# A change to a kernel

A Trainium2 kernel in raw Bass. Each change is traced through the code before it is run; then its result is given, and at the end why.

## The inputs

From the reference program:

~~~python
kernel_name = 'mk_seq_postln_d2_jaxref_r8_59ee39'
~~~

The reference program's inputs, by name, type and shape:

~~~text
L0_attn_x: float32 [16, 256, 256]
L0_attn_W_in: float32 [256, 1312]
L0_attn_A_log: float32 [64]
L0_attn_dt_bias: float32 [64]
L0_attn_B_norm_bias: float32 [1, 64]
L0_attn_C_norm_bias: float32 [1, 64]
L0_attn_W_out: float32 [512, 256]
L0_ffn_wq_gate: int32 [704, 256]
L0_ffn_s_gate: float32 [704]
L0_ffn_wq_up: int32 [704, 256]
L0_ffn_s_up: float32 [704]
L0_ffn_wq_down: int32 [256, 704]
L0_ffn_s_down: float32 [256]
L1_attn_w_qkv: float32 [768, 256]
L1_attn_w_swiglu: float32 [2048, 256]
L1_attn_w_out: float32 [256, 1024]
L1_ffn_W_up: float32 [16, 448, 256]
L1_ffn_W_gate: float32 [16, 448, 256]
L1_ffn_W_down: float32 [16, 256, 448]
L1_ffn_gate_inp: float32 [16, 256]
~~~

## The kernel

This version passes the check below. Parts that the changes do not touch are left out, as marked.

~~~python
from contextlib import ExitStack
import numpy as np
import concourse.bass as bass
from concourse import mybir
F32 = mybir.dt.float32
BF16 = mybir.dt.bfloat16
I32 = mybir.dt.int32
U32 = mybir.dt.uint32
ALU = mybir.AluOpType
ACT = mybir.ActivationFunctionType
AX_X = mybir.AxisListType.X
P = 128
T = 256
NT = T // P
D = 256
# ... lines 16 to 21 left out
LV = 7
# ... lines 23 to 26 left out
NE = 16
TOPK = 4
EH = 448
EC = 112
EJ = EH // EC
WP = 6
UN = 16
# ... lines 34 to 48 left out
LEVELS = (0, 6, 1, 5, 2, 4, 3)
# ... lines 50 to 87 left out
class Signal:
    def __init__(self, sem, per):
        self.sem, self.per = sem, per
    def at(self, s, k=None):
        return s * self.per + (self.per if k is None else k)
    def before(self, s):
        return s * self.per
def later(s, n=1):
    return not isinstance(s, int) or s >= n
class Carrier:
    def __init__(self, eng, sem):
        self.eng, self.sem = eng, sem
# ... lines 100 to 103 left out
        self.eng, self.sem, self.per, self.k, self.s = eng, sem, per, 0, 0
# ... lines 105 to 118 left out
    return a.broadcast_to(shape)
ORDER = {
    "SP": ("CE C7 A0 N0 A2 WL.0 WL.1 AR C9 WL.2 WL.3 WL.4 WL.5 CF"),
# ... lines 122 to 129 stand in the diff
           "AY.4 AU.7 B5.3 AY.5 B5.4 G4.0+ A4.6 B5.5 AY.6 B5.6 A4.7 AY.7 B5.7 G4.1+ G4.2+ A5 B6 WL.5 B6L A6"),
}
SHIFT_OF = {"N": 1, "W": 0, "G": 0, "F": 0, "A": 0, "B": -1, "C": -2, "D": -3}
def run_skewed(eng, order, nseq, pieces):
    def one_round(i):
        for entry in order.split():
# ... lines 136 to 138 left out
            if not isinstance(i, int) or 0 <= s < nseq:
                pieces[whole](s, *([int(k)] if k else []))
    first, end = 3, max(3, nseq - 1)
# ... lines 142 to 146 left out
    for i in range(end, nseq + 3):
# ... lines 148 to 153 left out
def build(nc, ins, out):
    nseq = ins["x"].shape[0] // T
    ntok = nseq * T
# ... lines 157 to 164 left out
    assert nseq == NE
    xg_dram = nc.dram_tensor("xg_dram", [NT * P, DI], F32).ap()
    with ExitStack() as whole:
# ... lines 168 to 174 left out
        w_all = nc.alloc_sbuf_tensor_at("w_all", [P, NE, WU + WD], BF16, offset=w_start)
        layers_block(nc, ins, nseq, cap, ntile, ident, waited, small, base, table, meta_dram, x3_dram, sums_dram, split_ug, split_dn, xg_dram,
# ... lines 177 to 179 left out
        combine_block(nc, nseq, waited, sums_dram, out)
# ... lines 181 to 196 left out
def layers_block(nc, ins, nseq, cap, ntile, ident, waited, small, base, table, meta_dram, x3_dram, sums_dram, split_ug, split_dn, xg_dram,
                 w_all, weights_in, w_start):
    with ExitStack() as ctx:
        def sb(name, shape, dt=F32):
            return ctx.enter_context(nc.sbuf_tensor(name, shape, dt))
        def sig(name, per):
            return Signal(ctx.enter_context(nc.semaphore(name)), per)
# ... lines 204 to 208 left out
        xT = sb("xT", [P, DC, T])
# ... lines 210 to 258 left out
        x1 = sb("x1", [P, NT, D])
# ... lines 260 to 269 left out
        x1T = sb("x1T", [P, DC, T])
        sg = sb("sg", [P, 2, T])
        hT = sb("hT", [P, SJ, T])
        x2 = sb("x2", [P, NT, D])
        yc = sb("yc", [P, NT, D])
        w_route = sb("w_route", [P, DC, NE])
        x_row = sb("x_row", [P, NT, D])
        power = sb("power", [P, 4])
# ... lines 278 to 283 stand in the diff
        x3 = sb("x3", [P, NT, D])
        x3T = sb("x3T", [P, DC, T])
        x3_parts = sb("x3_parts", [P, NT, 2, D], BF16)
        logits = sb("logits", [P, NT, NE])
# ... lines 288 to 302 left out
        nothing = sb("nothing", [P, NT * D])
# ... lines 304 to 309 left out
        tri = r1[:, 0, :]
        passed = r1[:, 1, 0:ntile]
# ... lines 312 to 327 left out
                   (w_sw[:, :, :], ins["w_sw"].rearrange("(c p) n -> p c n", p=P)),
                   (w_so[:, :, :], ins["w_so"].rearrange("(c p) n -> p c n", p=P)),
                   (w_route[:, :, :], ins["w_route"].rearrange("(c p) n -> p c n", p=P))]
        first_loaded = sig("first_loaded", 16 * len(loads_first))
        setup_loaded = sig("setup_loaded", 16 * len(loads))
        weights_loaded = sig("weights_loaded", 16 * len(loads_b))
        dequantised = sig("dequantised", 6)
        setup_done = sig("setup_done", 1)
        padding_in = sig("padding_in", 16)
        nothing_set = sig("nothing_set", 2)
        sums_cleared = sig("sums_cleared", 16 * 2)
        padding_stored = sig("padding_stored", 16 * (NE + 1))
        a_exp = sig("a_exp", 1)
        xT_in = sig("xT_in", 16)
        x_row_in = sig("x_row_in", 16)
        rest_projected = sig("rest_projected", NT)
        x_projected = sig("x_projected", NT)
        z_projected = sig("z_projected", NT)
# ... lines 346 to 376 left out
        yn_ready = sig("yn_ready", NT)
        yn_transposed = sig("yn_transposed", NT)
        ynT_ready = sig("ynT_ready", NT)
# ... lines 380 to 385 stand in the diff
        pool_b = sig("pool_b", 4)
        dve_g = sig("dve_g", DVE_G)
        dve_a = sig("dve_a", DVE_A)
# ... lines 389 to 394 left out
        x2_ready = sig("x2_ready", NT)
# ... lines 396 to 409 left out
        x3_ready = sig("x3_ready", NT)
# ... lines 411 to 419 left out
        x3_stored = sig("x3_stored", 16 * 3)
# ... lines 421 to 431 left out
        def _(sp):
            sp_carrier = Carrier(sp, waited)
            def load_x(s):
                if later(s):
                    sp.wait_ge(z_projected.sem, z_projected.before(s))
                sp.dma_start(xT[:, :, :], ins["xT"].rearrange("(c p) t -> p c t", p=P)[:, :, bass.ds(s * T, T)]
                             ).then_inc(xT_in.sem, 16)
            def load_rows(s):
                if later(s):
                    sp.wait_ge(x1_ready.sem, x1_ready.before(s))
                sp.dma_start(x_row[:, :, :], ins["x"][bass.ds(s * T, T), :].rearrange("(t p) d -> p t d", p=P)
# ... lines 443 to 446 left out
            def load_rest(s):
                if not isinstance(s, int) or s > 0:
                    return
                for to, src in loads_b:
                    sp.dma_start(to, src).then_inc(weights_loaded.sem, 16)
                sp.dma_start(padding[:, :, :], ins["empty"]).then_inc(padding_in.sem, 16)
                sp.wait_ge(nothing_set.sem, nothing_set.at(0))
                for sums in sums_dram:
                    sp.dma_start(sums[nseq * T:nseq * T + P, :], nothing[:, 0:D]).then_inc(sums_cleared.sem, 16)
                sp.wait_ge(padding_in.sem, padding_in.at(0))
                for e in range(NE + 1):
                    sp.dma_start(meta_dram[e * cap:(e + 1) * cap, :].rearrange("(p i) w -> p i w", p=P),
                                 padding[:, :, :]).then_inc(padding_stored.sem, 16)
            def store_x3(s):
                sp.wait_ge(x3_ready.sem, x3_ready.at(s))
                sp.dma_start(sums_dram[0][bass.ds(s * T, T), :].rearrange("(t p) d -> p t d", p=P), x3[:, :, :]
                             ).then_inc(x3_stored.sem, 16)
                sp.dma_start(sums_dram[1][bass.ds(s * T, T), :].rearrange("(t p) d -> p t d", p=P),
                             nothing[:, :].rearrange("p (t d) -> p t d", d=D)).then_inc(x3_stored.sem, 16)
            def store_parts(s):
                sp.wait_ge(x3_split.sem, x3_split.at(s))
                sp.dma_start(x3_dram[bass.ds(s * T, T), :].rearrange("(t p) d -> p t d", p=P),
                             x3_parts[:, :, :, :].rearrange("p t h d -> p t (h d)")).then_inc(x3_stored.sem, 16)
            def load_piece(e, k):
                rows, width, a, cols = weight_piece(k)
                to = w_stage[0:rows, k % 2, 0:width]
                if k < 2 * DC:
                    src = ins["w_ug"][bass.ds(e, 1), a * P:(a + 1) * P, cols].rearrange("e p n -> p (e n)")
                else:
                    to = to.rearrange("p (j d) -> p j d", d=D)
                    src = ins["w_dn"][bass.ds(e, 1)].rearrange("e (j p) d -> p (e j) d", p=EC)[:, a, :]
                sp.dma_start(to, src).then_inc(piece_in[k % 2].sem, 16)
# ... lines 479 to 492 left out
            def store_xg(s):
                sp.wait_ge(xg_ready.sem, xg_ready.at(s))
                sp_carrier.take()
                if later(s):
                    for part in xgs_in:
                        sp.wait_ge(part.sem, part.before(s))
# ... lines 499 to 501 left out
            for to, src in loads_first:
                sp.dma_start(to, src).then_inc(first_loaded.sem, 16)
            for to, src in loads:
                sp.dma_start(to, src).then_inc(setup_loaded.sem, 16)
            def load_first(s):
                if isinstance(s, int) and s == nseq - 2:
                    for n in range(2):
                        sp.wait_ge(piece_stored[n].sem, piece_stored[n].at(NE - 1))
                    sp.wait_ge(x1_ready.sem, x1_ready.at(nseq - 1))
                    for e in range(EARLY_A):
                        load_weights(sp, e, w_all, weights_in, split_ug, split_dn)
            def load_second(s):
                if isinstance(s, int) and s == nseq - 2:
                    sp.wait_ge(yc_ready.sem, yc_ready.at(nseq - 1))
                    for e in range(EARLY_A, EARLY_B):
                        load_weights(sp, e, w_all, weights_in, split_ug, split_dn)
            run_skewed(sp, ORDER["SP"], nseq, {"CE": load_first, "CF": load_second, "A2": store_xg, "N0": lambda s: None if isinstance(s, int) and s == 0 else load_x(s), "AR": load_rest, "A0": load_rows, "C7": store_x3, "C9": store_parts, "WL": store_piece})
            for n in range(2):
                sp.wait_ge(piece_stored[n].sem, piece_stored[n].at(NE - 1))
            sp.wait_ge(sums_cleared.sem, sums_cleared.at(0))
            sp.wait_ge(x3_stored.sem, x3_stored.at(nseq - 1))
        @block.tensor
        def _(pe):
            mm = nc.tensor.matmul
            pe_carrier = Carrier(pe, waited)
            def project(t, first, width, bank, done):
                for c in range(DC):
                    last = mm(pa[:, bank + t, 0:width], xT[:, c, t * P:(t + 1) * P],
                              w_in[:, c, first:first + width], start=c == 0, stop=c == DC - 1)
                last.then_inc(done.sem, 1)
            def g1(s):
# ... lines 533 to 535 left out
                if later(s):
                    pe.wait_ge(masked_ready.sem, masked_ready.before(s))
                    pe.wait_ge(cb_copied.sem, cb_copied.before(s))
# ... lines 539 to 543 left out
            def f3(s, t):
                if later(s):
                    pe.wait_ge(norm1[0].sem, norm1[0].before(s))
# ... lines 547 to 577 left out
            def a3_late(s):
# ... lines 579 to 594 left out
            def a5(s, t):
# ... lines 596 to 607 left out
            def transposes(rows, ready, done, s, bank=0):
                pe.wait_ge(ready.sem, ready.at(s))
                for c in range(DC):
                    for t in range(NT):
                        last = nc.tensor.transpose(pb[:, bank, c * T + t * P:c * T + (t + 1) * P],
                                                   rows[:, t, c * P:(c + 1) * P], ident)
                last.then_inc(done.sem, 1)
            def b1_first(s):
                transposes(x1, x1_ready, rows_transposed, s)
            def b1(s, j):
                if j == 0:
                    if isinstance(s, int) and s == 0:
                        pe.wait_ge(dequantised.sem, dequantised.at(0))
                        pe.wait_ge(weights_loaded.sem, weights_loaded.at(0))
                    pe.wait_ge(columns_ready.sem, columns_ready.at(s, 1))
                rows = min(P, FH - j * P)
                if j >= 2:
                    pe.wait_ge(ffn_h.sem, ffn_h.at(s, j - 1))
                for w, weight in enumerate((w_gate, w_up)):
                    for c in range(DC):
                        last = mm(pb[0:rows, 1 + j % 2, w * T:(w + 1) * T], weight[:, c, j * P:j * P + rows],
                                  x1T[:, c, :], start=c == 0, stop=c == DC - 1)
                last.then_inc(ffn_projected.sem, 1)
            def b2(s, t):
                if t == 0:
                    if later(s):
                        pe.wait_ge(meta_ready.sem, meta_ready.before(s))
# ... lines 635 to 643 left out
            def b3_first(s):
                transposes(x2n, x2n_ready, rows_transposed, s)
            def b3(s, t):
# ... lines 647 to 669 left out
            def b5(s, j):
# ... lines 671 to 674 left out
                for w in range(2):
                    for c in range(DC):
                        o = (1 - w) * SH + j * P
                        last = mm(pb[:, 1 + j % 2, w * T:(w + 1) * T], w_sw[:, c, o:o + P], x1T[:, c, :],
# ... lines 679 to 687 left out
            def c7(s):
                transposes(x3, x3_ready, x3_transposed, s, 3)
# ... lines 690 to 705 left out
            run_skewed(pe, ORDER["PE"], nseq, {
                "G1": g1, "G2": g2, "F3": f3, "A2": a2, "A2L": a2_late, "A3": a3, "A3L": a3_late, "A4": a4, "A5": a5, "A6": a6,
                "B1T": b1_first, "B1": b1, "B2": b2, "B3T": b3_first, "B3": b3, "B3V": b3_v, "B4": b4, "B5T": b5_first,
                "B5": b5, "B6": b6, "C7": c7, "C7L": c7_late, "C8": c8})
# ... lines 710 to 714 left out
        def _(act):
            act_f = nc.scalar.activation
            act.wait_ge(first_loaded.sem, first_loaded.at(0))
            act_f(neg_a[:, :], neg_a[:, :], ACT.Exp).then_inc(a_exp.sem, 1)
            def g1(s):
                for t in range(NT):
                    act.wait_ge(rest_projected.sem, rest_projected.at(s, t + 1))
                    act_f(rest[:, t, :], pa[:, 2 + t, 0:REST], ACT.Copy).then_inc(rest_copied.sem, 1)
            def g2(s):
                act.wait_ge(v_ready.sem, v_ready.at(s))
                act_f(eu[:, :, :], vl[:, :, :], ACT.Exp).then_inc(eu_ready.sem, 1)
            def g3(s):
                act.wait_ge(w_ready.sem, w_ready.at(s))
                act_f(lnw[:, :, :], vl[:, :, 0:H], ACT.Ln).then_inc(ln_ready.sem, 1)
            def g4(s):
                if later(s):
                    act.wait_ge(y_added.sem, y_added.at(s - 1, 1))
                for t in range(NT):
                    act.wait_ge(x_projected.sem, x_projected.at(s, t + 1))
                    act_f(xs[:, t, :], pa[:, 2 + t, :], ACT.Silu).then_inc(xs_ready.sem, 1)
            def f3(s):
                for t in range(NT):
                    act.wait_ge(z_projected.sem, z_projected.at(s, t + 1))
                    act_f(zs[:, t, :], pa[:, t, :], ACT.Silu).then_inc(zs_ready.sem, 1)
            def a2(s):
                act.wait_ge(steps_ready.sem, steps_ready.at(s))
                act_f(alpha[:, :, :], d_a[:, :, :], ACT.Exp).then_inc(alpha_ready.sem, 1)
            def a2_sin(s):
                act.wait_ge(ang_ready.sem, ang_ready.at(s))
                act_f(cs[:, :, :, :], ang[:, :, :, :], ACT.Sin).then_inc(sin_ready.sem, 1)
            def a2_late(s):
                act.wait_ge(decay_sums.sem, decay_sums.at(s))
                act_f(decay[:, :, :, :].rearrange("p k t h -> p (k t h)"),
                      pa[:, 0:2, :].rearrange("p b n -> p (b n)"), ACT.Exp)
                act_f(from_first[:, :, :], pa[:, 0:2, :].rearrange("p b (k t h) -> p (b k) t h", t=NT, h=H)[:, 0:LV, 0, :],
                      ACT.Exp).then_inc(decay_ready.sem, 1)
            def a3(s):
                act.wait_ge(bc_transposed.sem, bc_transposed.at(s))
                act_f(bcT[:, :, :, :].rearrange("n t m l -> n (t m l)"), pa[0:N, 3, :], ACT.Copy
                      ).then_inc(bcT_ready.sem, 1)
            def a3_late(s):
                act.wait_ge(cb_ready.sem, cb_ready.at(s))
                act_f(cb_cross[:, :], pa[:, 3, 0:P], ACT.Copy).then_inc(cb_copied.sem, 1)
            def a5(s):
                act.wait_ge(y_added.sem, y_added.at(s))
                for t in range(NT):
                    act_f(sq_a[:, :], y[:, t, :], ACT.Square, accum_out=yss[:, t:t + 1]).then_inc(yss_ready.sem, 1)
                    act.wait_ge(yss_ready.sem, yss_ready.at(s, t + 1))
            def a5_late(s):
                for t in range(NT):
                    act.wait_ge(yn_transposed.sem, yn_transposed.at(s, t + 1))
                    act_f(ynT[:, t, :, :].rearrange("p c l -> p (c l)"), pa[:, t, :], ACT.Copy
# ... lines 767 to 772 stand in the diff
            def b1_first(s):
                transposed(rows_transposed, columns_ready, s, k=1)
            def b1(s, j):
                rows = min(P, FH - j * P)
# ... lines 777 to 779 left out
                act_f(sg[0:rows, j % 2, :], pb[0:rows, 1 + j % 2, 0:T], ACT.Silu,
                      scale=s_gu[0:rows, 0, j:j + 1]).then_inc(ffn_silu.sem, 1)
            def b3_first(s):
                transposed(rows_transposed, columns_ready, s, k=2)
            def b3(s):
                for t in range(NT):
                    act.wait_ge(qk_projected.sem, qk_projected.at(s, t + 1))
                    for m in range(2):
                        act_f(sq_b[:, :], pb[:, 1 + t, m * D:(m + 1) * D], ACT.Square,
                              accum_out=qk_ss[:, t, m:m + 1]).then_inc(qk_ss_ready.sem, 1)
                        act.wait_ge(qk_ss_ready.sem, qk_ss_ready.at(s, 2 * t + m + 1))
            def b3_late(s):
                act.wait_ge(qk_rms_ready.sem, qk_rms_ready.at(s))
                for t in range(NT):
                    act_f(wv[:, t, 0, :], pb[:, 1 + t, D:2 * D], ACT.Exp, scale=qk_ss[:, t, 1:2]
                          ).then_inc(kq_exp.sem, 1)
                for t in range(NT):
                    act_f(eq[:, t, :], pb[:, 1 + t, 0:D], ACT.Exp, scale=qk_ss[:, t, 0:1]).then_inc(kq_exp.sem, 1)
            def b5_first(s):
                transposed(rows_transposed, columns_ready, s, k=3)
            def b5(s, j):
# ... lines 801 to 803 left out
                act_f(sg[:, j % 2, :], pb[:, 1 + j % 2, 0:T], ACT.Silu).then_inc(sw_silu.sem, 1)
            def c7(s):
                transposed(x3_transposed, x3T_ready, s, x3T, 3)
            def c7_late(s):
                act.wait_ge(logits_done.sem, logits_done.at(s))
                act_f(logits[:, :, :].rearrange("p t e -> p (t e)"), pb[:, 3, 0:NT * NE], ACT.Copy
                      ).then_inc(logits_copied.sem, 1)
            def c8(s):
                act.wait_ge(choice_ready.sem, choice_ready.at(s, 1))
                act_f(ez[:, :, :], ez[:, :, :], ACT.Exp).then_inc(top_exp.sem, 1)
            def high(e, k):
# ... lines 815 to 817 left out
                    act.wait_ge(piece_stored[k % 2].sem, piece_stored[k % 2].at(e, 16 * (k // 2)))
                elif later(e):
                    act.wait_ge(piece_stored[k % 2].sem, piece_stored[k % 2].before(e))
                act_f(w_parts[0:rows, k % 2, 0, 0:width], w_stage[0:rows, k % 2, 0:width], ACT.Copy
# ... lines 822 to 828 stand in the diff
            carrier = Carrier(pool, waited)
            pg = Chain(pool, pool_g.sem, pool_g.per)
            pa_ = Chain(pool, pool_a.sem, pool_a.per)
            pb_ = Chain(pool, pool_b.sem, pool_b.per)
            nc.gpsimd.memset(nothing[:, :], 0.0).then_inc(nothing_set.sem, 1)
# ... lines 834 to 841 left out
            def deviation(chain, norm, mv, s):
                pool.wait_ge(norm[0].sem, norm[0].at(s))
                carrier.take()
                chain.step(nc.gpsimd.tensor_scalar(mv[:, :, 1:2], mv[:, :, 1:2], 1e-5, None, ALU.add))
                nc.gpsimd.tensor_tensor(mv[:, :, 1:2], mv[:, :, 1:2], power[:, 0:NT].unsqueeze(2), ALU.pow
                                        ).then_inc(norm[1].sem, 1)
# ... lines 848 to 852 left out
            def a5(s):
# ... lines 854 to 856 left out
            def a6(s):
                pa_.go_on(s)
                deviation(pa_, norm1, mv1, s)
                pa_.end()
            def b2(s):
# ... lines 862 to 864 left out
                nc.gpsimd.tensor_scalar(scales[:, 0:NT], mv2[:, :, 1], 1.0, LN_EPS, ALU.mult, ALU.add)
                pb_.step(nc.gpsimd.tensor_scalar(scales[:, NT:2 * NT], mv2[:, :, 1], 1.0 + RMS_EPS, RMS_EPS * LN_EPS,
                                                 ALU.mult, ALU.add))
                nc.gpsimd.tensor_tensor(scales[:, :], scales[:, :], power[:, :], ALU.pow).then_inc(norm2[1].sem, 1)
            def b3(s):
# ... lines 870 to 880 left out
            def select(s, part):
                if part == 0:
                    if isinstance(s, int) and s == 0:
                        pool.wait_ge(setup_loaded.sem, setup_loaded.at(0))
                    if later(s):
                        pool.wait_ge(u_ready.sem, u_ready.before(s))
# ... lines 887 to 897 left out
            def b6(s):
                pb_.go_on(s)
                deviation(pb_, norm3, mv2, s)
                pb_.end()
            def c7(s):
                pool.wait_ge(x3_ready.sem, x3_ready.at(s))
                if later(s):
                    pool.wait_ge(x3_stored.sem, x3_stored.before(s))
                carrier.take()
                nc.gpsimd.tensor_copy(x3_parts[:, :, 0, :], x3[:, :, :]).then_inc(x3_split.sem, 1)
                pool.wait_ge(x3_split.sem, x3_split.at(s, 1))
                carrier.take()
                nc.gpsimd.tensor_tensor(x3_parts[:, :, 1, :], x3[:, :, :], x3_parts[:, :, 0, :], ALU.subtract
                                        ).then_inc(x3_split.sem, 1)
            def d8(s):
                if isinstance(s, int) and s == 0:
                    pool.wait_ge(padding_stored.sem, padding_stored.at(0))
# ... lines 915 to 921 left out
            run_skewed(pool, ORDER["POOL"], nseq, {"G1": g1, "A2": a2, "AX": select, "A2L": a2_late, "A5": a5, "A6": a6, "B2": b2, "B3": b3,
                                                   "B6": b6, "C7": c7, "D8": d8})
            pool.wait_ge(meta_stored.sem, meta_stored.at(nseq - 1))
        @block.vector
        def _(dve):
# ... lines 927 to 934 left out
            vec.tensor_scalar(bc_bias[:, 1, :], bc_bias[:, 1, :], float(N) ** -0.5, None, ALU.mult)
            vec.memset(base[:, :], 0.0)
            vec.memset(masked[:, :, :], 0.0)
            vec.memset(meta[:, :, :, :], 0)
            for t in range(NT):
                last = vec.tensor_scalar(tok[:, t:t + 1], small[:, SM_P:SM_P + 1], float(t * P), None, ALU.add)
            last.then_inc(setup_done.sem, 1)
            dve.wait_ge(setup_done.sem, setup_done.at(0))
            def b_and_c():
                return rest[:, :, 0:2 * N].rearrange("p t (m n) -> p t m n", n=N)
            def g1(s):
                cg.start(s)
                dve.wait_ge(rest_copied.sem, rest_copied.at(s))
                o = 2 * N
# ... lines 949 to 957 left out
            def g4(s, k):
# ... lines 959 to 978 left out
                vec.tensor_tensor(q[:, :, :], dt[:, :, :], ld[:, :, :], ALU.subtract)
# ... lines 980 to 984 left out
            def a2(s):
# ... lines 986 to 995 left out
                ca.step(vec.tensor_scalar(turns[:, :, :, :], turns[:, :, :, :], MAGIC, None, ALU.subtract))
# ... lines 997 to 1003 left out
            def a2_rope(s):
# ... lines 1005 to 1013 left out
                vec.tensor_tensor(bcr[:, :, :, half:N], bct[:, :, :, half:N], bcu[:, :, :, 0:half], ALU.subtract
# ... lines 1015 to 1020 left out
            def by_half(to, src):
                return vec.copy_predicated(to, spread(right[:, :], 2, H), src)
# ... lines 1023 to 1027 left out
            def a3_late(s):
# ... lines 1029 to 1046 left out
            def decayed(s, n):
# ... lines 1048 to 1053 left out
                src, by = (xgs[:, LEVELS[n], :], from_first[:, LEVELS[n], :]) if n < LV else (xg[:, 0, :], decay[:, LV, 0, :])
                vec.tensor_tensor(by_head(u[:, n % US, :]), by_head(src), spread(by, 2, HD), ALU.mult
# ... lines 1056 to 1074 left out
            def a5(s):
# ... lines 1076 to 1078 left out
                    vec.scalar_tensor_tensor(y[:, t, :], y[:, t, :], yss[:, t:t + 1], zs[:, t, :], ALU.mult, ALU.mult
                                             ).then_inc(yn_ready.sem, 1)
            def a6(s):
# ... lines 1082 to 1095 stand in the diff
                        vec.tensor_scalar(w[:, :, :], w[:, :, :].bitcast(I32), -128.0, None, ALU.add
                                          ).then_inc(dequantised.sem, 1)
                    vec.tensor_scalar(w_down[:, 0:FJ - 1, :], w_down[:, 0:FJ - 1, :].bitcast(I32), -128.0, None, ALU.add
                                      ).then_inc(dequantised.sem, 1)
                    r = FH - (FJ - 1) * P
                    vec.tensor_scalar(w_down[0:r, FJ - 1, :], w_down[0:r, FJ - 1, :].bitcast(I32), -128.0, None, ALU.add
                                      ).then_inc(dequantised.sem, 1)
                    dve.wait_ge(dequantised.sem, dequantised.at(0, 4))
                    vec.tensor_tensor(w_down[:, 0:FJ - 1, :], w_down[:, 0:FJ - 1, :], spread(s_down[:, :], 1, FJ - 1),
                                      ALU.mult).then_inc(dequantised.sem, 1)
                    vec.tensor_tensor(w_down[0:r, FJ - 1, :], w_down[0:r, FJ - 1, :], s_down[0:r, :],
                                      ALU.mult).then_inc(dequantised.sem, 1)
            def statistics(chain, src, stats, mv, norm):
                for t in range(NT):
                    last = vec.bn_stats(stats[:, t, :], src[:, t, :])
                chain.step(last)
                carrier.take()
# ... lines 1113 to 1123 stand in the diff
                vec.scalar_tensor_tensor(hT[0:rows, j, :], pb[0:rows, 1 + j % 2, T:2 * T], s_gu[0:rows, 1, j:j + 1],
# ... lines 1125 to 1130 stand in the diff
                                           ALU.add))
                statistics(cb_, r2, st2, mv2, norm2)
            def b2_late(s):
                dve.wait_ge(norm2[1].sem, norm2[1].at(s))
                for o, to, done in ((NT, x2n, x2n_ready), (0, x2, x2_ready)):
                    for t in range(NT):
                        vec.tensor_scalar(to[:, t, :], r2[:, t, :], mv2[:, t, 0:1], scales[:, o + t:o + t + 1],
                                          ALU.subtract, ALU.mult).then_inc(done.sem, 1)
            def b3(s):
# ... lines 1140 to 1159 left out
            def b5(s, j):
                dve.wait_ge(sw_silu.sem, sw_silu.at(s, j + 1))
                vec.tensor_tensor(hT[:, j, :], pb[:, 1 + j % 2, T:2 * T], sg[:, j % 2, :], ALU.mult
                                  ).then_inc(sw_h.sem, 1)
            def b6(s):
                cb_.go_on(s)
                dve.wait_ge(sw_out.sem, sw_out.at(s))
                cb_.step(vec.scalar_tensor_tensor(r2[:, :, :], x2[:, :, :], 2.0,
# ... lines 1168 to 1176 stand in the diff
                carrier.take()
                for t in range(NT):
                    last = vec.max(top[:, t, :], logits[:, t, :])
# ... lines 1180 to 1183 left out
                vec.tensor_tensor(ez[:, :, :], top[:, :, 0:TOPK], top[:, :, 0:1].broadcast_to([P, NT, TOPK]),
                                  ALU.subtract).then_inc(choice_ready.sem, 1)
# ... lines 1186 to 1191 left out
                with nc.allow_low_precision(reason="sums of at most one one are exact"):
                    vec.tensor_reduce(chosen[:, :, :], hot[:, :, :, :].rearrange("p t j e -> p t e j"), AX_X, ALU.add
                                      ).then_inc(choice_ready.sem, 1)
            def c8(s):
# ... lines 1196 to 1199 left out
                if later(s):
                    dve.wait_ge(meta_stored.sem, meta_stored.before(s))
# ... lines 1202 to 1204 left out
                vec.tensor_scalar(tok[:, :], tok[:, :], float(T), None, ALU.add)
# ... lines 1206 to 1218 left out
            def low(e, k):
                rows, width = weight_piece(k)[:2]
                dve.wait_ge(piece_high.sem, piece_high.at(e, k + 1))
                vec.tensor_tensor(w_parts[0:rows, k % 2, 1, 0:width], w_stage[0:rows, k % 2, 0:width],
                                  w_parts[0:rows, k % 2, 0, 0:width], ALU.subtract).then_inc(piece_low.sem, 1)
            run_skewed(dve, ORDER["DVE"], nseq, {
                "WL": low, "G1": g1, "G2": g2, "G4": g4, "A2": a2, "A2R": a2_rope, "A2L": a2_late, "A3L": a3_late, "AV": to_second,
                "AU": decayed, "A4": a4, "AY": a4_sum, "A5": a5, "A6": a6, "A6L": a6_late, "B1": b1, "B2": b2, "B2L": b2_late,
                "B3": b3, "B4E": b4_first, "B4": b4, "B5": b5, "B6": b6, "B6L": b6_late, "C7L": c7_late, "C8": c8})
# ... lines 1228 to 1233 left out
            steps.step(vec.tensor_scalar(tiles_of, tiles_of, MAGIC, 1.0, ALU.subtract, ALU.max))
# ... lines 1235 to 1245 left out
            steps.step(vec.tensor_tensor(slots_of, number[0:1, :], pa[0:1, 1, 0:ntile], ALU.subtract))
# ... lines 1247 to 1257 left out
def experts_block(nc, ntok, cap, ntile, ident, waited, small, base, table, meta_dram, x3_dram, sums_dram, split_ug, split_dn, w_all, weights_in):
    with ExitStack() as ctx:
        def sb(name, shape, dt=F32):
            return ctx.enter_context(nc.sbuf_tensor(name, shape, dt))
        def sig(name, per):
            return Signal(ctx.enter_context(nc.semaphore(name)), per)
# ... lines 1264 to 1275 left out
        py = ctx.enter_context(nc.psum_tensor("py", [P, 2, 512], F32))
# ... lines 1277 to 1310 left out
        def _(sp):
            carrier = Carrier(sp, waited)
            def turn_x(r, m):
                i, b = UN * r + m, m % XS
                if later(i, XS):
# ... lines 1316 to 1320 left out
            def turn_h(r, m):
                i, b = UN * r + m, m % XS
                if later(i, XS):
# ... lines 1324 to 1336 left out
        def _(pe):
# ... lines 1338 to 1344 left out
            def up_gate(r, m):
# ... lines 1346 to 1351 left out
                if later(i, 2):
                    pe.wait_ge(hid_ready.sem, hid_ready.at(i - 2))
                for w in (1, 0):
                    if w == 0:
                        if m + 1 < UN and (not isinstance(i, int) or i + 1 < ntile):
                            expert_of(r, m, 1)
                        if later(i, 3):
# ... lines 1359 to 1367 left out
            def down(r, m):
# ... lines 1369 to 1371 left out
                if later(i, 2):
# ... lines 1373 to 1389 left out
        def _(act):
            act_f = nc.scalar.activation
            carrier = Carrier(act, waited)
            def load_meta(r, m):
                i = UN * r + m
                if later(i, UN):
                    act.wait_ge(y_stored[m % 2].sem, y_stored[m % 2].at(pair(r - 1, m)))
                    carrier.take()
                if later(i, XS):
# ... lines 1399 to 1402 left out
            def gate_part(r, m):
                i = UN * r + m
                act.wait_ge(ug_done.sem, ug_done.at(i, 1))
                if later(i):
                    act.wait_ge(hid_ready.sem, hid_ready.before(i))
                act_f(gate[:, :], pu[:, 2 * (m % 2) + 1, 0:EH], ACT.Silu).then_inc(gate_ready.sem, 1)
            def h_part(r, m):
# ... lines 1410 to 1412 left out
                if later(i, 2):
                    before = turn(r + (m - 2) // UN, (m - 2) % UN)
                    act.wait_ge(h_turned[(m - 2) % XS].sem, h_turned[(m - 2) % XS].at(before))
                    carrier.take()
                act.wait_ge(hid_ready.sem, hid_ready.at(i))
                act_f(hs[:, m % 2, 0, :, 0:EC], hid[:, :].rearrange("p (j l) -> p j l", j=EJ), ACT.Copy
# ... lines 1419 to 1425 left out
        def _(dve):
            vec = nc.vector
            carrier = Carrier(dve, waited)
            def hidden(r, m):
                i = UN * r + m
                if later(i):
                    dve.wait_ge(h_split.sem, h_split.before(i))
# ... lines 1433 to 1437 left out
            def h_part(r, m):
                i = UN * r + m
                dve.wait_ge(h_high.sem, h_high.at(i))
                vec.tensor_tensor(hs[:, m % 2, 1, :, 0:EC], hid[:, :].rearrange("p (j l) -> p j l", j=EJ),
                                  hs[:, m % 2, 0, :, 0:EC], ALU.subtract).then_inc(h_split.sem, 1)
            def y_part(r, m):
                i = UN * r + m
                dve.wait_ge(down_done.sem, down_done.at(i))
                if later(i, XS):
# ... lines 1447 to 1455 left out
        def _(pool):
            carrier = Carrier(pool, waited)
            def gather(r, m):
                i, b = UN * r + m, m % XS
                pool.wait_ge(meta_in[b].sem, meta_in[b].at(turn(r, m)))
                if later(i, XS):
# ... lines 1462 to 1467 left out
            def scatter(r, m):
                i = UN * r + m
                if later(i, 2):
# ... lines 1471 to 1485 left out
def combine_block(nc, nseq, waited, sums_dram, out):
    CS = 4 if nseq % 4 == 0 else 1
    with ExitStack() as ctx:
        def sb(name, shape, dt=F32):
            return ctx.enter_context(nc.sbuf_tensor(name, shape, dt))
        def sig(name, per):
            return Signal(ctx.enter_context(nc.semaphore(name)), per)
# ... lines 1493 to 1495 left out
        mv = sb("mv", [P, CS, NT, 2])
        offset = sb("offset", [P, CS, NT, 1])
# ... lines 1498 to 1506 left out
        offset_ready = sig("offset_ready", 1)
# ... lines 1508 to 1510 left out
        def sequences(eng, run):
            for i in range(min(2 * CS, nseq)):
                run(i, i % CS, i // CS)
            if nseq > 2 * CS:
                with eng.Fori(2, nseq // CS) as r:
# ... lines 1516 to 1518 left out
        def _(sp):
            def load(i, m, r):
                if later(i, CS):
                    sp.wait_ge(summed.sem, summed.at(i - CS))
                for n, sums in enumerate(sums_dram):
                    sp.dma_start(rows[:, m, n, :, :], sums[bass.ds(i * T, T), :].rearrange("(t p) d -> p t d", p=P)
# ... lines 1525 to 1527 left out
        def _(pool):
# ... lines 1529 to 1531 left out
            def deviation(i, m, r):
                pool.wait_ge(variance_ready.sem, variance_ready.at(i))
                carrier.take()
                nc.gpsimd.tensor_scalar(mv[:, m, :, 1:2], mv[:, m, :, 1:2], LN_EPS, None, ALU.add
                                        ).then_inc(shifted.sem, 1)
                pool.wait_ge(shifted.sem, shifted.at(i))
                nc.gpsimd.tensor_tensor(mv[:, m, :, 1:2], mv[:, m, :, 1:2], spread(power[:, :], 1, NT), ALU.pow
# ... lines 1539 to 1541 left out
        def _(dve):
# ... lines 1543 to 1545 left out
            def sums(i, m, r):
                chain.start(i)
                dve.wait_ge(loaded[m].sem, loaded[m].at(r))
                if later(i, CS):
# ... lines 1550 to 1557 left out
                for t in range(NT):
                    last = vec.bn_aggr(mv[:, m, t, :], st[:, t, :])
                last.then_inc(variance_ready.sem, 1)
                chain.end()
            def offsets(i, m, r):
                dve.wait_ge(deviation_ready.sem, deviation_ready.at(i))
                vec.scalar_tensor_tensor(offset[:, m, :, :], mv[:, m, :, 0:1], -1.0, mv[:, m, :, 1:2], ALU.mult, ALU.mult
                                         ).then_inc(offset_ready.sem, 1)
            def step(i, m, r):
                sums(i, m, r)
                if later(i):
                    offsets(i - 1, (m - 1) % CS, r + (m - 1) // CS)
            sequences(dve, step)
            offsets(nseq - 1, CS - 1, nseq // CS - 1)
        @block.scalar
        def _(act):
            def store(i, m, r):
                act.wait_ge(offset_ready.sem, offset_ready.at(i))
                if later(i, CS):
                    act.wait_ge(stored[m].sem, stored[m].at(r - 1))
                for t in range(NT):
                    last = nc.scalar.activation(fin[:, m, t, :], res[:, m, t, :], ACT.Identity, scale=mv[:, m, t, 1:2],
                                                bias=offset[:, m, t, :])
                last.then_inc(normed.sem, 1)
                act.wait_ge(normed.sem, normed.at(i))
                act.dma_start(out[bass.ds(i * T, T), :].rearrange("(t p) d -> p t d", p=P), fin[:, m, :, :]
                              ).then_inc(stored[m].sem, 16)
            sequences(act, store)
            for m in range(CS):
                act.wait_ge(stored[m].sem, stored[m].at(nseq // CS - 1))
def host_arrays(i):
# ... lines 1589 to 1592 left out
    s_gu = np.stack([np.pad(a(f"L0_ffn_s_{n}"), (0, pad)).reshape(FJ, P).T for n in ("gate", "up")], 1)
    return {
        "x": x, "xT": x.T,
# ... lines 1596 to 1599 left out
        "w_gate": a("L0_ffn_wq_gate").T, "w_up": a("L0_ffn_wq_up").T, "w_down": a("L0_ffn_wq_down").T,
        "s_gu": s_gu, "s_down": np.broadcast_to(a("L0_ffn_s_down"), (P, D)),
        "w_qkv": a("L1_attn_w_qkv").T, "w_sw": a("L1_attn_w_swiglu").T, "w_so": a("L1_attn_w_out").T,
        "w_route": a("L1_ffn_gate_inp").T,
# ... lines 1604 to 1620 left out
~~~

## The check

Each version is built for the chip and then run in the instruction-level simulator with its race detector on. The run must end, and the outputs must be finite and agree with the reference within bounds. A version can fail by a data race, a semaphore race, a deadlock, NaN or inf, wrong values, a read of memory that it has not written, or a refusal by the build. The simulator fills memory that was never written with NaN and refuses most reads of bytes that still belong to an earlier tile.

## Change 1, to the kernel above

~~~diff
--- before.py
+++ after.py
@@ -122,8 +122,8 @@
     "PE": ("C7 A2 C7L F3.0 F3.1 B1T A2L B1.0 C8 A3 B1.1 B1.2 B1.3 B1.4 A3L B1.5 B2.0 B2.1 A4.0 A4.1 G1+ B3T B3.0 B3.1 A4.2 "
            "B3V A4.3 A4.4 B4.0 B4.1 G2.0+ G2.1+ B5T A4.5 B5.0 B5.1 B5.2 B5.3 B5.4 A4.6 A4.7 B5.5 B5.6 B5.7 B6.0 B6.1 A5.0 "
            "A5.1 A6.0 A6.1"),
-    "ACT": ("A2 C7 WH.0 A2S F3 B1T C7L C8 A2L B1.0 WH.1 A3 B1.1 B1.2 B1.3 B1.4 B1.5 WH.2 WH.3 A3L G1+ B3T G2+ WH.4 B3 B3L "
-           "G4+ B5T B5.0 B5.1 B5.2 B5.3 WH.5 B5.4 B5.5 B5.6 B5.7 G3+ A5 A5L"),
+    "ACT": ("A2 A6L- C7 WH.0 A2S F3 B1T C7L C8 A2L B1.0 WH.1 A3 B1.1 B1.2 B1.3 B1.4 B1.5 WH.2 WH.3 A3L G1+ B3T G2+ WH.4 B3 B3L "
+           "G4+ B5T B5.0 B5.1 B5.2 B5.3 WH.5 B5.4 B5.5 B5.6 B5.7 G3+ B6L A5 A5L"),
     "POOL": ("A6- A2 A2L AX.0 AX.1 C7 B2 G1+ B3 D8+ A5 B6"),
     "DVE": ("A2 A6L- A2R C7L C8 B1.0 A2L B1.1 WL.0 WL.1 B1.2 AV B1.3 B1.4 AU.0 AU.1 AU.2 B1.5 A3L AU.3 WL.2 B2 AU.4 AU.5 "
            "B2L G1+ A4.0 A4.1 G2+ AY.0 AY.1 A4.2 A4.3 B3 WL.3 B4E B4.0 B4.1 AU.6 AY.2 AY.3 B5.0 A4.4 A4.5 B5.1 WL.4 B5.2 "
@@ -278,6 +278,8 @@
         r1 = sb("r1", [P, NT, D])
         st1 = sb("st1", [P, NT, 6])
         mv1 = sb("mv1", [P, NT, 2])
+        offset1 = sb("offset1", [P, NT, 1])
+        offset3 = sb("offset3", [P, NT, 1])
         r2 = sb("r2", [P, NT, D])
         st2 = sb("st2", [P, NT, 6])
         mv2 = sb("mv2", [P, NT, 2])
@@ -380,6 +382,7 @@
         out_projected = sig("out_projected", 1)
         x1_ready = sig("x1_ready", NT)
         bc_squares, bc_rms, y_rms = (sig(n, 1) for n in ("bc_squares", "bc_rms", "y_rms"))
+        offset1_ready, offset3_ready = sig("offset1_ready", 1), sig("offset3_ready", 1)
         norm1, norm2, norm3 = ((sig(f"variance{n}", 1), sig(f"deviation{n}", 1)) for n in (1, 2, 3))
         pool_g = sig("pool_g", 1)
         pool_a = sig("pool_a", 2)
@@ -767,6 +770,19 @@
                           ).then_inc(ynT_ready.sem, 1)
                 if isinstance(s, int) and s == 0:
                     act.wait_ge(weights_loaded.sem, weights_loaded.at(0))
+            def normalise(s, src, mv, offset, offset_ready, to, done):
+                act.wait_ge(offset_ready.sem, offset_ready.at(s))
+                for t in range(NT):
+                    act_f(to[:, t, :], src[:, t, :], ACT.Identity, scale=mv[:, t, 1:2], bias=offset[:, t, :]
+                          ).then_inc(done.sem, 1)
+            def a6_late(s):
+                if later(s):
+                    act.wait_ge(x2_ready.sem, x2_ready.before(s))
+                normalise(s, r1, mv1, offset1, offset1_ready, x1, x1_ready)
+            def b6_late(s):
+                if later(s):
+                    act.wait_ge(x3_stored.sem, x3_stored.before(s))
+                normalise(s, r2, mv2, offset3, offset3_ready, x3, x3_ready)
             def transposed(done, ready, s, to=x1T, bank=0, k=None):
                 act.wait_ge(done.sem, done.at(s, k))
                 act_f(to[:, :, :].rearrange("p c t -> p (c t)"), pb[:, bank, :], ACT.Copy).then_inc(ready.sem, 1)
@@ -822,7 +838,7 @@
                       ).then_inc(piece_high.sem, 1)
             run_skewed(act, ORDER["ACT"], nseq, {
                 "WH": high, "G1": g1, "G2": g2, "G3": g3, "G4": g4, "F3": f3, "A2": a2, "A2S": a2_sin, "A2L": a2_late, "A3": a3,
-                "A3L": a3_late, "A5": a5, "A5L": a5_late, "B1T": b1_first, "B1": b1, "B3T": b3_first, "B3": b3, "B3L": b3_late,
+                "A3L": a3_late, "A5": a5, "A5L": a5_late, "A6L": a6_late, "B6L": b6_late, "B1T": b1_first, "B1": b1, "B3T": b3_first, "B3": b3, "B3L": b3_late,
                 "B5T": b5_first, "B5": b5, "C7": c7, "C7L": c7_late, "C8": c8})
         @block.gpsimd
         def _(pool):
@@ -1082,14 +1098,14 @@
                 ca.go_on(s)
                 dve.wait_ge(out_projected.sem, out_projected.at(s))
                 dve.wait_ge(x_row_in.sem, x_row_in.at(s))
+                if later(s):
+                    dve.wait_ge(x1_ready.sem, x1_ready.before(s))
                 ca.step(vec.tensor_tensor(r1[:, :, :], x_row[:, :, :], pa[:, 0, :].rearrange("p (t d) -> p t d", t=NT),
                                           ALU.add))
                 statistics(ca, r1, st1, mv1, norm1)
                 ca.end()
             def a6_late(s):
-                if later(s):
-                    dve.wait_ge(x2_ready.sem, x2_ready.before(s))
-                normalise(s, r1, mv1, norm1, x1, x1_ready)
+                offsets(s, mv1, norm1, offset1, offset1_ready)
                 if isinstance(s, int) and s == 0:
                     dve.wait_ge(weights_loaded.sem, weights_loaded.at(0))
                     for w in (w_gate, w_up):
@@ -1113,11 +1129,10 @@
                 for t in range(NT):
                     last = vec.bn_aggr(mv[:, t, :], stats[:, t, :])
                 last.then_inc(norm[0].sem, 1)
-            def normalise(s, src, mv, norm, to, done):
+            def offsets(s, mv, norm, offset, done):
                 dve.wait_ge(norm[1].sem, norm[1].at(s))
-                for t in range(NT):
-                    vec.tensor_scalar(to[:, t, :], src[:, t, :], mv[:, t, 0:1], mv[:, t, 1:2], ALU.subtract, ALU.mult
-                                      ).then_inc(done.sem, 1)
+                vec.scalar_tensor_tensor(offset[:, :, :], mv[:, :, 0:1], -1.0, mv[:, :, 1:2], ALU.mult, ALU.mult
+                                         ).then_inc(done.sem, 1)
             def b1(s, j):
                 rows = min(P, FH - j * P)
                 dve.wait_ge(ffn_silu.sem, ffn_silu.at(s, j + 1))
@@ -1125,6 +1140,8 @@
                                          sg[0:rows, j % 2, :], ALU.mult, ALU.mult).then_inc(ffn_h.sem, 1)
             def b2(s):
                 cb_.start(s)
+                if later(s):
+                    dve.wait_ge(x3_ready.sem, x3_ready.before(s))
                 dve.wait_ge(ffn_out.sem, ffn_out.at(s))
                 dve.wait_ge(x1_ready.sem, x1_ready.at(s))
                 cb_.step(vec.tensor_tensor(r2[:, :, :], pb[:, 3, :].rearrange("p (t d) -> p t d", t=NT), x1[:, :, :],
@@ -1168,9 +1185,7 @@
                                                   pb[:, 3, :].rearrange("p (t d) -> p t d", t=NT), ALU.mult, ALU.add))
                 statistics(cb_, r2, st2, mv2, norm3)
             def b6_late(s):
-                if later(s):
-                    dve.wait_ge(x3_stored.sem, x3_stored.before(s))
-                normalise(s, r2, mv2, norm3, x3, x3_ready)
+                offsets(s, mv2, norm3, offset3, offset3_ready)
             def c7_late(s):
                 cb_.go_on(s)
                 dve.wait_ge(logits_copied.sem, logits_copied.at(s))
~~~

### Trace

1. Hunks in order.
   - ACT order: `A6L-` goes in after `A2`, and `B6L` between `G3+` and `A5`.
   - SBUF: `offset1` and `offset3`, each [128, 2, 1] fp32, 8 bytes a partition.
   - Semaphores: `offset1_ready` and `offset3_ready`, 1 per sequence.
   - ACT gains `normalise`, `a6_late`, `b6_late` (reads `r1`/`r2`, `mv1`/`mv2` and offsets; writes `x1`/`x3`), entered in its dictionary.
   - DVE `a6`: new wait on `x1_ready.before(s)`.
   - DVE `a6_late`: the `x2_ready` wait goes, and `offsets` replaces `normalise`.
   - DVE `offsets` computes -mean × factor.
   - DVE `b2`: new wait on `x3_ready.before(s)`.
   - DVE `b6_late`: the `x3_stored` wait goes, and `offsets` replaces `normalise`.

2. Arithmetic and operands. ACTIVATE computes `func(scale * in + bias)`. With `scale=mv[:, t, 1:2]` and `bias=offset[:, t, :]` the result is in·f − mean·f, equal to the old (in − mean)·f. Both pointers are [128,1] fp32 in SBUF, which the Trainium skill (ScalarE: Activation LUTs) allows. `combine_block` runs the same form. `offsets` gives [128,2,1] from [128,2,1] operands of one tensor, so partitions agree. Legal and finite.

3. Counts. `x1_ready` and `x3_ready` are 2 per sequence, and ACT's `normalise` increments once for each t in 0..1. `offset1_ready` and `offset3_ready` get one increment per sequence, and `at(s)` = s+1. For s=0, 1, 15 the waits are 1, 2, 16. The counts agree.

4. Can DVE overwrite `r1` or `mv1` while ACT still reads them? `a6(1)` now has `dve.wait_ge(x1_ready.sem, x1_ready.before(s))`, value 2, which both ACT writes of sequence 0 must have reached. `mv1` and `offset1` are rewritten later on DVE, behind that wait. For `r2`, `mv2` and `offset3` the wait in `b2`, `x3_ready.before(s)`, does the same; `b6` of one sequence comes after its own `b2`. These reuse hazards are covered.

5. Can ACT overwrite `x1` or `x3` too early? `a6_late` on ACT waits `x2_ready.before(s)`, which comes after DVE's `b2` read of `x1`; the B1T transposes were already awaited by ACT through `rows_transposed`. `b6_late` waits `x3_stored.before(s)`, 48 per sequence, covering the SP store and the parts store that follows Pool's split. PE's transposes of `x3` were awaited by ACT's own `c7`. The moved waits stand on the engine that now writes.

6. Placement of `A6L-`. On DVE round i runs `A2 A6L- A2R`; on ACT `A2 A6L- C7`. Read as the old DVE entry, `A6L-` is sequence i−1. ACT's `a6_late` needs DVE's `offsets`, which needs Pool's `A6-`, first in Pool's order, whose variance comes from DVE `A6` at the end of round i−1. ACT's `A2` needs `steps_ready` of the current sequence, produced before this point by a step that does not need `x1` of i−1 as far as the printed lines show. ACT's B1T for i−1 follows. No cycle appears here.

7. Placement of `B6L`. `SHIFT_OF` gives "B": −1 and "A": 0, so in round i `B6L` handles sequence i−1 and `A5` sequence i. Round 0 skips `B6L` (s=−1). Round 1 is the first with both:
   - ACT tail: `G3+ B6L A5 A5L`, that is, `B6L(0)`, then `A5(1)`.
   - DVE tail: `G4.1+ G4.2+ A5 B6 WL.5 B6L A6`, that is, `A5(1)`, `B6(0)`, `WL.5`, `B6L(0)`.

   What does ACT's `B6L(0)` need? `act.wait_ge(offset_ready.sem, offset_ready.at(s))`, that is `offset3_ready` ≥ 1. The only increment is in DVE's `offsets`, called from DVE's `b6_late(0)`, behind DVE's `A5(1)`.

8. Does DVE's `A5(1)` need ACT's `A5(1)`? It runs `scalar_tensor_tensor(y[:, t, :], y[:, t, :], yss[:, t:t + 1], zs[:, t, :], ...)`. `yss` is written by ACT's `a5`: `act_f(sq_a[:, :], y[:, t, :], ACT.Square, accum_out=yss[:, t:t + 1])`. The statistic for sequence 1 exists only after ACT's `A5(1)`. DVE's opening lines (1076–1078) are left out, as are those of Pool's `a5`, and the signal `y_rms` is declared for this factor. The printed dependence itself is real: the starting version is race free and right, so DVE waits, directly or through Pool, on ACT's squares of the same sequence. DVE also multiplies `y` in place, which ACT's squares must have read first.

9. Close the loop for round 1. ACT stands at `B6L(0)` waiting for `offset3_ready` = 1. DVE stands at `A5(1)`, needing `yss` from ACT's `A5(1)`, which is queued behind `B6L(0)`. DVE cannot reach `B6(0)` or `B6L(0)`. Could another engine supply the increment? No other printed line increments `offset3_ready`. Could ACT skip ahead? The Trainium skill (TensorE: Matmul & The Clock Gate) calls ACT and DVE strict FIFO, and the wait is an instruction in ACT's stream. In the starting order ACT had no `B6L` and went straight to `A5`, so the edge is new.

10. Remaining place: Pool's `A5 B6` order makes the same demand; `B6` there waits for `norm3[0]` from DVE's `B6(0)`, also behind DVE's `A5(1)`. It gives no way out.

11. Weighing. Reuse waits, counts and operands hold. The ACT entry `B6L A5` against DVE's `A5 B6 WL.5 B6L` forms a cycle on every schedule, first in round 1, before any output is stored. The forecast is a deadlock; the one reservation is that DVE's wait line in `a5` is unprinted, though the data demand it.

Verdict before the run: it deadlocks (chance of passing: 4 in 100).

### Result

The version deadlocked.

~~~text
DeadlockException: Deadlock detected!
simulate(): machine quiescent with 51 timeline(s) still parked — deadlock:
  core 0 I-161: parked on SemWait { wait: SyncWait { sync_type: semaphore, id: 213, ant_name: Some("piece_low"), wait_mode: sem_ge_imm, wait_value: Some(12), wait_reg: None }, receive_overhead_ns: 0 }
  core 0 I-1932: parked on SemWait { wait: SyncWait { sync_type: semaphore, id: 161, ant_name: Some("offset3_ready"), wait_mode: sem_ge_imm, wait_value: Some(1), wait_reg: None }, receive_overhead_ns: 8 }
  core 0 I-2599: parked on SemWait { wait: SyncWait { sync_type: semaphore, id: 151, ant_name: Some("yss_ready"), wait_mode: sem_ge_imm, wait_value: Some(4), wait_reg: None }, receive_overhead_ns: 8 }
  core 0 I-3476: parked on SemWait { wait: SyncWait { sync_type: semaphore, id: 159, ant_name: Some("y_rms"), wait_mode: sem_ge_imm, wait_value: Some(2), wait_reg: None }, receive_overhead_ns: 7 }
[cut]
~~~

## Trying a fix

Steps 7 to 9 found it. I-1932, on `offset3_ready` at 1, is ACT's `B6L(0)`; `yss_ready` at 4 and `y_rms` at 2 are sequence-1 counts of the blocked `A5` work. `B6L` must follow ACT's `A5`. The other timelines are cut.

~~~diff
--- before.py
+++ after.py
@@ -124,5 +124,5 @@
            "A5.1 A6.0 A6.1"),
     "ACT": ("A2 A6L- C7 WH.0 A2S F3 B1T C7L C8 A2L B1.0 WH.1 A3 B1.1 B1.2 B1.3 B1.4 B1.5 WH.2 WH.3 A3L G1+ B3T G2+ WH.4 B3 B3L "
-           "G4+ B5T B5.0 B5.1 B5.2 B5.3 WH.5 B5.4 B5.5 B5.6 B5.7 G3+ B6L A5 A5L"),
+           "G4+ B5T B5.0 B5.1 B5.2 B5.3 WH.5 B5.4 B5.5 B5.6 B5.7 G3+ A5 A5L B6L"),
     "POOL": ("A6- A2 A2L AX.0 AX.1 C7 B2 G1+ B3 D8+ A5 B6"),
     "DVE": ("A2 A6L- A2R C7L C8 B1.0 A2L B1.1 WL.0 WL.1 B1.2 AV B1.3 B1.4 AU.0 AU.1 AU.2 B1.5 A3L AU.3 WL.2 B2 AU.4 AU.5 "
~~~

ACT now issues the squares of `A5(1)` and the copies of `A5L(1)` before waiting for `offset3_ready`, so DVE can pass `A5`, `B6` and `B6L`. PE's `A6` also gets `ynT` first, and ACT's next `C7` still follows `B6L`. Counts and space are unchanged. The remaining risk is a race or an early weight load that the deadlock hid, in left-out lines; the printed reuse waits cover `r1`, `r2`, `x1` and `x3`. Chance of passing: 86 in 100.

The patched version stopped with an error in the simulator.

~~~text
RuntimeError: Attempt to update semaphore #215 stored2 but uncleared and last updated by piece_stored1
~~~

### A second try, on top of the first

The first patch cured its fault: the deadlock is gone, and a fault that it hid now shows. Semaphore 215 was last raised as `piece_stored1` of `layers_block` and is raised again, uncleared, as `stored2`, likely one of `stored[m]` in `combine_block`. The change's line `offset1_ready, offset3_ready = sig("offset1_ready", 1), sig("offset3_ready", 1)` takes two more semaphores. Likely the later blocks used to find enough fresh numbers and now run into used ones; the allocator and its clearing are not printed. The repair must return the semaphore count to its old value. `variance1` and `variance3` can each count two steps: `bn_aggr`, then `offsets`, both on DVE. Pool's `deviation` then waits for 2s+1 and ACT's `normalise` for 2s+2. This keeps one producing engine for each semaphore; `norm2` stays at one.

~~~diff
--- before.py
+++ after.py
@@ -383,6 +383,6 @@
         x1_ready = sig("x1_ready", NT)
         bc_squares, bc_rms, y_rms = (sig(n, 1) for n in ("bc_squares", "bc_rms", "y_rms"))
-        offset1_ready, offset3_ready = sig("offset1_ready", 1), sig("offset3_ready", 1)
-        norm1, norm2, norm3 = ((sig(f"variance{n}", 1), sig(f"deviation{n}", 1)) for n in (1, 2, 3))
+        norm1, norm2, norm3 = ((sig(f"variance{n}", 1 if n == 2 else 2), sig(f"deviation{n}", 1)) for n in (1, 2, 3))
+        offset1_ready, offset3_ready = norm1[0], norm3[0]
         pool_g = sig("pool_g", 1)
         pool_a = sig("pool_a", 2)
@@ -857,5 +857,5 @@
                 return nc.gpsimd.tensor_tensor(ap, ap, exponent(ap), ALU.pow)
             def deviation(chain, norm, mv, s):
-                pool.wait_ge(norm[0].sem, norm[0].at(s))
+                pool.wait_ge(norm[0].sem, norm[0].at(s, 1))
                 carrier.take()
                 chain.step(nc.gpsimd.tensor_scalar(mv[:, :, 1:2], mv[:, :, 1:2], 1e-5, None, ALU.add))
~~~

The semaphore count is the starting version's again, so the later blocks should get their old numbers. The second increment of `norm[0]` comes after Pool's counted wait, through `deviation`, and the next sequence's comes after ACT's reads. PE's `f3` now waits for `offsets` of the previous sequence too, which DVE reaches without that `f3`. A left-out user of `norm1[0]` or `norm3[0]` could need another count, and the allocator is inferred. Chance of passing: 82 in 100.

The patched version passed the check.

The run confirms both repairs together; the patched version was not run on a chip. The last patch cures the reuse by giving back two semaphores, and gives up a little freedom: PE's `f3` now waits for the previous `offsets` too. That left-out allocation and clearing explain the error remains a guess, and no run isolates the second patch from the first or shows either shared signal to be needed alone. The second try said that the repair must return the semaphore count to its old value. That is too strict: clearing the number before its reuse would also answer the error, but the lines where that would be done are not printed.

## Why change 1 failed

The order rule comes from the code and the Trainium skill (TensorE: Matmul & The Clock Gate), which gives ScalarE, VectorE and GpSimdE strict FIFO queues: a wait must not precede its own engine's instruction that the awaited value needs. The starting kernel had no `B6L` on ACT. A chip would hang too (not run): these are true semaphore waits in in-order streams.

The second rule is the simulator's: a semaphore number that passes to a new signal while an earlier signal has left it raised must be cleared before the new signal updates it. The starting version's smaller count likely kept `stored2` off a used number.

The trace in hindsight. The forecast was right, and by the true cause. Step 9 decided it, and it holds.

Step 8 rested on left-out lines, the waits that open DVE's and Pool's `a5`. The message supports the step, though it names no engine. Step 6 rested partly on unprinted producers of `steps_ready`; the patched version keeps `A6L-` in the same place and passes, which closes it for the simulator.

Step 3 checked the counts of the two new signals, but no step asked what two more semaphores do to the numbers that later blocks receive. The deadlock hid that second fault until the first try removed it.

To carry over. When work moves to another engine's fixed order, trace its new wait back through the producer's queue, and check that nothing ahead of that producer needs a later entry of the waiting engine in the same round. When the change adds semaphores, check also which numbers later blocks will reuse and whether those are cleared.
